# A change to a kernel

A Trainium2 kernel in raw Bass. Each change is traced through the code before it is run; then its result is given, and at the end why.

## The inputs

The reference program's inputs, by name, type and shape:

~~~text
x: float32 [256, 512]
src: int32 [4096]
dst: int32 [4096]
edge_weight: float32 [4096]
L0_gnn_W: float32 [512, 512]
L0_gnn_b: float32 [512]
L0_gnn_diffusion_weights: float32 [4]
L0_ffn_gw1: float32 [512, 256]
L0_ffn_gb1: float32 [256]
L0_ffn_gw2: float32 [256, 8]
L0_ffn_gb2: float32 [8]
L0_ffn_we1: float32 [8, 512, 1024]
L0_ffn_be1: float32 [8, 1024]
L0_ffn_we2: float32 [8, 1024, 512]
L0_ffn_be2: float32 [8, 512]
L1_gnn_weight: float32 [512, 512]
L1_gnn_bias: float32 [512]
L1_ffn_Wr: float32 [8, 512]
L1_ffn_W1: float32 [8, 64, 512]
L1_ffn_W2: float32 [8, 512, 64]
L2_gnn_alpha: float32 [1]
L2_gnn_beta: float32 [1]
L2_gnn_sigma: float32 [1]
L2_ffn_Wg: float32 [512, 16]
L2_ffn_bg: float32 [16]
L2_ffn_We: float32 [16, 512, 512]
L2_ffn_be: float32 [16, 512]
L3_gnn_W: float32 [512, 1024]
L3_gnn_b: float32 [512]
L3_ffn_Wr: float32 [512, 8]
L3_ffn_br: float32 [8]
L3_ffn_W1: float32 [8, 512, 64]
L3_ffn_b1: float32 [8, 64]
L3_ffn_W2: float32 [8, 64, 512]
L3_ffn_b2: float32 [8, 512]
~~~

## The kernel

This version passes the check below. Parts that the changes do not touch are left out, as marked.

~~~python
from contextlib import ExitStack
import concourse.bass as bass
from concourse import mybir
ALU = mybir.AluOpType
ACT = mybir.ActivationFunctionType
F32 = mybir.dt.float32
F32R = mybir.dt.float32r
BF16 = mybir.dt.bfloat16
I32 = mybir.dt.int32
U32 = mybir.dt.uint32
AX_X = mybir.AxisListType.X
P = 128
N = 256
NT = N // P
D = 512
DC = D // P
EDGES = 4096
EC = EDGES // P
EU = 4
HU = 8
EXPERTS = 8
H0 = 1024
HC = H0 // P
PIECES = HC // 2
LN_EPS = 1e-5
NORM_FLOOR = 1e-12
DIFFUSION_STEPS = 3
SMOOTH_STEPS = 10
GATES2 = 16
def build(nc, x, src, dst, edge_weight, L0_gnn_W, L0_gnn_b, L0_gnn_diffusion_weights, L0_ffn_gw1, L0_ffn_gb1,
# ... lines 31 to 34 left out
    with ExitStack() as ctx:
        def sb(name, shape, dt=F32):
            return ctx.enter_context(nc.sbuf_tensor(name, shape, dt))
        sems = {}
        def sig(name):
            if name not in sems:
                sems[name] = ctx.enter_context(nc.semaphore(name))
            return sems[name]
# ... lines 43 to 45 left out
        GIVEN = {
# ... lines 47 to 56 left out
        def at(stage, name, n):
            given = GIVEN[name]
            return sig(name), n + sum(k for s, k in given.items() if every.index(s) < every.index(stage))
        with ExitStack() as outside_experts:
            def early(name, shape):
                return outside_experts.enter_context(nc.sbuf_tensor(name, shape, F32))
            w0 = early("w0", [P, DC, D])
            w1_raw = early("w1_raw", [P, DC, D])
            loopT = early("loopT", [P, NT, N])
            loop = early("loop", [P, NT, N])
            loopTs = early("loopTs", [P, NT, N])
            twoT = early("twoT", [P, NT, N])
        w2_hi = sb("w2_hi", [P, PIECES, D], F32R)
        w2_lo = sb("w2_lo", [P, PIECES, D], F32R)
        hid_hi = sb("hid_hi", [P, HC, P], F32R)
        hid_lo = sb("hid_lo", [P, HC, P], F32R)
        X = sb("X", [P, NT, D])
        xn = sb("xn", [P, NT, D])
        xnT = sb("xnT", [P, DC, N])
        wide = sb("wide", [P, HC, N])
        halves = wide[:].rearrange("p k n -> p (k n)").rearrange("p (h t d) -> p h t d", h=2, t=NT)
        hid0 = wide[:, 0:HC // 2, :].rearrange("p k (h n) -> p (k h) n", n=P)
        spare = halves[:, 0]
        other = halves[:, 1]
        cur = sb("cur", [P, NT, D])
        acc = sb("acc", [P, NT, D])
        supT = sb("supT", [P, DC, N])
        gathT, gathT2 = (other[:, b, :].rearrange("p (c n) -> p c n", c=DC) for b in range(2))
        pickT = acc[:, 0, 0:N].rearrange("p (t n) -> p t n", t=NT)
        pickT2 = acc[:, 1, 0:N].rearrange("p (t n) -> p t n", t=NT)
        put2 = acc[:, 0, N:2 * N]
        y2 = cur[:, 0, :]
        touched = acc[:, 1, N:N + 8]
        put = sb("put", [P, 2, N], F32R)
        be1_now = sb("be1_now", [P, HC])
# ... lines 92 to 97 left out
        ident = sb("ident", [P, P])
        ones = sb("ones", [P, P])
        iota = sb("iota", [P, N], BF16)
# ... lines 101 to 109 left out
        hot_sr = sb("hot_sr", [P, EU, N], F32R)
        hot_dw = sb("hot_dw", [P, EU, 2 * N], F32R)
        cnt = sb("cnt", [P, NT, N])
        adj = sb("adj", [P, NT, N])
        adj_sum = sb("adj_sum", [P, NT])
        adj_inv = sb("adj_inv", [P, NT])
        wgt = sb("wgt", [P, NT, N])
        wgtT = sb("wgtT", [P, NT, N])
        mean_w = sb("mean_w", [P, NT, N])
        deg_inv = sb("deg_inv", [P, N])
        diff_w = sb("diff_w", [P, DIFFUSION_STEPS + 1])
        bias_rows = sb("bias_rows", [70, P])
        bias_cols = sb("bias_cols", [P, 70])
        gb2_b = sb("gb2_b", [P, EXPERTS])
# ... lines 124 to 152 left out
        cwT = sb("cwT", [EXPERTS, N])
        chosen = sb("chosen", [P, NT, EXPERTS], BF16)
        slot = sb("slot", [P, NT, EXPERTS])
        before = sb("before", [P, 4, 4 + EXPERTS])
        plan = sb("plan", [P, 2, EXPERTS], I32)
        off_diag = sb("off_diag", [P, NT, N])
        norm_diag = sb("norm_diag", [P, NT, P])
        cross = supT[:, 0:2, :]
        sim = supT[:, 2:4, :]
        sup = sb("sup", [P, NT, N])
        scaled, scaled2, poly = loop, loopT, twoT
        sc = sb("sc", [P, 16])
        norm = sb("norm", [P, NT])
        r2 = sb("r2", [P, NT])
        rb = sb("rb", [P, NT])
        meanT = sb("meanT", [P, DC])
# ... lines 169 to 184 left out
        PS = ctx.enter_context(nc.psum_tensor("PS", [P, 8, 512], F32))
        WARM = {'F0': 6, 'G0': 8, 'G1a': 8, 'G1b': 4, 'cwT': 5, 'G2a': 12, 'G2b': 12, 'F2a': 6, 'F2b': 10, 'F2c': 5, 'G3': 10}
        TR, OUT, SMALL, HID0, HID = 0, 2, 4, 4, 6
        YB, GB = 6, 7
# ... lines 189 to 191 left out
            def load(to, of, name):
                sp.dma_start(to, of).then_inc(sig(name), 16)
            def load_expert(e, u):
                load(we1_ring[u], L0_ffn_we1[bass.ds(e, 1)].rearrange("a (c p) n -> p (a c) n", p=P), f"ld_we1_slot{u}")
                load(we2_ring[u], L0_ffn_we2[bass.ds(e, 1)].rearrange("a (k p) n -> p (a k) n", p=P), f"ld_we2_slot{u}")
# ... lines 197 to 255 left out
        def _(pool):
            g = nc.gpsimd
            g.iota(iota[:], [[1, N]], base=0, channel_multiplier=0,
                   allow_small_or_imprecise_dtypes=True).then_inc(sig("const_iota"), 1)
            g.memset(ident[:], 0.0).then_inc(sig("pool_fill"), 1)
            g.memset(ones[:], 1.0).then_inc(sig("pool_fill"), 1)
            g.memset(neg_half[:], -0.5).then_inc(sig("pool_fill"), 1)
            pool.wait_ge(sig("pool_fill"), 3)
            g.affine_select(out=ident[:], in_=ident[:], compare_op=ALU.not_equal, fill=1.0, base=0,
                            pattern=[[-1, P]], channel_multiplier=1).then_inc(sig("const_ident"), 1)
            def inverse_std(s):
                for t in range(NT):
                    pool.wait_ge(*at(s, "var", t + 1))
                    g.tensor_scalar(rstd[:, t:t + 1], mv[:, t, 1:2], LN_EPS, None, ALU.add).then_inc(sig("var_eps"), 1)
                    pool.wait_ge(sig("var_eps"), NT * every.index(s) + t + 1)
                    g.tensor_tensor(rstd[:, t:t + 1], rstd[:, t:t + 1], neg_half[:, t:t + 1],
                                    ALU.pow).then_inc(sig("rstd"), 1)
# ... lines 273 to 276 left out
            g.memset(before[:], 0.0).then_inc(sig("const_upto"), 1)
            pool.wait_ge(sig("const_upto"), 1)
            g.affine_select(out=upto[:], in_=ones_b[:], compare_op=ALU.is_ge, fill=0.0, base=0,
                            pattern=[[1, P]], channel_multiplier=-1).then_inc(sig("const_upto"), 1)
            g.memset(spread[:], 1.0).then_inc(sig("const_spread"), 1)
            g.memset(off_diag[:], 1.0).then_inc(sig("const_mask"), 1)
            pool.wait_ge(sig("const_spread"), 1)
            g.affine_select(out=spread[:], in_=spread[:], compare_op=ALU.is_ge, fill=0.0, base=0,
                            pattern=[[1, D]], channel_multiplier=-64).then_inc(sig("const_spread"), 1)
            pool.wait_ge(sig("const_spread"), 2)
            g.affine_select(out=spread[:], in_=spread[:], compare_op=ALU.is_ge, fill=0.0, base=63,
                            pattern=[[-1, D]], channel_multiplier=64).then_inc(sig("const_spread"), 1)
            pool.wait_ge(sig("const_mask"), 1)
            for t in range(NT):
                g.affine_select(out=off_diag[:, t, :], in_=off_diag[:, t, :], compare_op=ALU.not_equal, fill=0.0,
                                base=t * P, pattern=[[-1, N]], channel_multiplier=1).then_inc(sig("const_mask"), 1)
            for s in ("F0", "G1", "F1", "G2"):
                inverse_std(s)
            pool.wait_ge(sig("G2_sumsq"), NT)
            g.tensor_scalar(rs[:], sm[:], NORM_FLOOR, None, ALU.max).then_inc(sig("G2_floored"), 1)
            pool.wait_ge(sig("G2_floored"), 1)
            g.tensor_tensor(rs[:], rs[:], neg_half[:], ALU.pow).then_inc(sig("G2_rnorm"), 1)
            for s in ("F2", "G3", "F3"):
                inverse_std(s)
        @block.vector
        def _(dve):
            v = nc.vector
            own = [0]
            def done(ins):
                own[0] += 1
                ins.then_inc(sig("dve_own"), 1)
                dve.wait_ge(sig("dve_own"), own[0])
            def row_stats(t):
                done(v.bn_stats(bn[:, t, :], X[:, t, :]))
                v.bn_aggr(mv[:, t, :], bn[:, t, :]).then_inc(sig("var"), 1)
            def normalise(s, t):
                dve.wait_ge(*at(s, "rstd", t + 1))
                v.tensor_scalar(xn[:, t, :], X[:, t, :], mv[:, t, 0:1], rstd[:, t:t + 1],
                                ALU.subtract, ALU.mult).then_inc(sig("xn"), 1)
            def norm_tile(s, t):
                row_stats(t)
                normalise(s, t)
# ... lines 319 to 351 left out
            def take_cwT(s, t):
                dve.wait_ge(*at(s, "cwT_ps", t + 1))
                v.tensor_copy(cwT[:, t * P:(t + 1) * P], PS[0:EXPERTS, SMALL + t, 0:P]).then_inc(sig("cwT"), 1)
            def take_support(s):
                dve.wait_ge(*at(s, "supT_ps", 1))
                v.tensor_copy(supT[:, 0:2, :], PS[:, TR, :]).then_inc(sig("supT0"), 1)
# ... lines 358 to 363 left out
            def one_hots(i):
                for u in range(HU):
                    v.tensor_scalar(hot_s8[:, bass.ds(i, 1), u], iota[:], ends8[:, 0, bass.ds(i, 1), u], None,
                                    ALU.is_equal)
                    v.tensor_scalar(hot_d8[:, bass.ds(i, 1), u], iota[:], ends8[:, 1, bass.ds(i, 1), u], None,
                                    ALU.is_equal).then_inc(sig("hot"), 1)
# ... lines 370 to 378 left out
            def take_h(t):
                dve.wait_ge(sig("G0_h"), t + 1)
                v.tensor_tensor(cur[:, t, :], PS[:, OUT + t, :], b0_b[:], ALU.add).then_inc(sig("G0_cur"), 1)
# ... lines 382 to 435 left out
                top2("F0", t, gb2_b, True)
            dve.wait_ge(sig("F0_place"), 1)
            place = PS[:, GB, 0:NT * EXPERTS].rearrange("p (t e) -> p t e", t=NT)
            done(v.tensor_tensor(slot[:], place, chosen[:], ALU.mult))
            v.tensor_scalar(before[:, 0, 4:4 + EXPERTS], PS[:, GB, 2 * EXPERTS:3 * EXPERTS], float(P), None, ALU.is_gt)
            done(v.tensor_scalar(slot[:], slot[:], -1.0, None, ALU.add))
            def pick_tokens(e):
                for t in range(NT):
                    ins = v.tensor_scalar(pickT[:, t, :], iota[:, 0:P], slot[:, t, bass.ds(e, 1)], None, ALU.is_equal)
                ins.then_inc(sig("F0_pickT"), 1)
            pick_tokens(0)
            for t in range(NT):
                take_cwT("F0", t)
            v.tensor_copy(plan[:, 0, :], before[:, 0, 4:4 + EXPERTS])
            done(v.tensor_tensor(before[:, 1, 4:4 + EXPERTS], before[:, 0, 3:3 + EXPERTS],
# ... lines 451 to 461 left out
            def weighted(g):
                for u in range(EU):
                    v.tensor_scalar(hot_sr[:, u, :], iota[:], ends[:, 0, bass.ds(g, 1), u], None, ALU.is_equal)
                    v.tensor_scalar(hot_dw[:, u, 0:N], iota[:], ends[:, 1, bass.ds(g, 1), u],
                                    hi[:, bass.ds(g, 1), u], ALU.is_equal, ALU.mult)
                    v.tensor_scalar(hot_dw[:, u, N:2 * N], iota[:], ends[:, 1, bass.ds(g, 1), u],
                                    lo[:, bass.ds(g, 1), u], ALU.is_equal, ALU.mult).then_inc(sig("hotw"), 1)
            weighted(0)
            dve.wait_ge(sig("F0_plan"), 1)
            def add_block(e):
                for t in range(NT):
                    ins = v.scalar_tensor_tensor(X[:, t, :], in0=PS[:, OUT + t, :], scalar=cw[:, t, bass.ds(e, 1)],
                                                 in1=X[:, t, :], op0=ALU.mult, op1=ALU.add)
                return ins
            def add_expert(e):
                dve.wait_ge(sig("F0_scattered"), e + 1)
                dve.wait_ge(sig("F0_added"), e + 1)
                add_block(e).then_inc(sig("F0_added"), 1)
            def weights_lo(u, k, e):
                dve.wait_ge(sig("F0_w2_hi"), e * HC + (k + 1))
                v.tensor_tensor(w2_lo[:, k % PIECES, :], we2_ring[u][:, k, :], w2_hi[:, k % PIECES, :].bitcast(F32),
                                ALU.subtract).then_inc(sig("F0_w2_lo"), 1)
            def hidden_lo(h, e):
                dve.wait_ge(sig("F0_hid_hi"), e * 2 + (h + 1))
                half = slice(h * HC // 2, (h + 1) * HC // 2)
                v.tensor_tensor(hid_lo[:, half, :], hid0[:, half, :], hid_hi[:, half, :].bitcast(F32),
                                ALU.subtract).then_inc(sig("F0_hid_lo"), 1)
            def expert(g, u, first=False, last=False):
                e = g * 2 + u
                second = dve.value_load(plan[0:1, 0, bass.ds(e, 1)], min_val=0, max_val=1)
                s = dve.value_load(plan[0:1, 1, bass.ds(e, 1)], min_val=0, max_val=EXPERTS)
                if not last:
                    dve.wait_ge(sig("F0_gath_ps"), e * 2 + 2)
                    pick_tokens(e + 1)
                for k in range(PIECES):
                    weights_lo(u, k, e)
                hidden_lo(0, e)
                if not first:
                    add_expert(e - 1)
                else:
                    for t in range(NT):
                        dve.wait_ge(*at("F0", "out", t + 1))
                        ins = v.tensor_tensor(X[:, t, :], PS[:, OUT + t, :], X[:, t, :], ALU.add)
                    ins.then_inc(sig("F0_added"), 1)
                hidden_lo(1, e)
                for k in range(PIECES, HC):
                    weights_lo(u, k, e)
                dve.wait_ge(sig("F0_w2_used"), e * HC + HC)
                dve.wait_ge(sig("F0_y_hi"), e + 1)
                v.tensor_tensor(y_lo[:], PS[:, YB, :], y_hi[:].bitcast(F32), ALU.subtract).then_inc(sig("F0_y_lo"), 1)
                with dve.If(second > 0):
                    for t in range(NT):
                        ins = v.tensor_scalar(pickT2[:, t, :], iota[:, P:2 * P], slot[:, t, bass.ds(e, 1)], None,
                                              ALU.is_equal)
                    ins.then_inc(sig("second_dve"), 1)
                    dve.wait_ge(sig("second_pe"), s * 5 + 5)
                    dve.wait_ge(sig("F0_added"), e + 1)
                    add_block(e).then_inc(sig("second_dve"), 1)
                    dve.wait_ge(sig("second_dve"), s * 2 + 2)
                    v.memset(touched, 0.0)
                if not last:
                    dve.wait_ge(sig("hotw_used"), e * EU + EU)
                    weighted(e + 1)
            expert(0, 0, first=True)
            expert(0, 1)
            with dve.Fori(1, EXPERTS // 2 - 1) as i:
                for u in range(2):
                    expert(i, u)
            for u in range(2):
                expert(EXPERTS // 2 - 1, u, last=u == 1)
            dve.wait_ge(sig("hotw_used"), EC)
            for t in range(NT):
                ins = v.tensor_copy(wgt[:, t, :], PS[:, TR + t, 0:N])
            done(ins)
            for t in range(NT):
                v.tensor_tensor(wgt[:, t, :], PS[:, TR + t, N:2 * N], wgt[:, t, :], ALU.add).then_inc(sig("wgt"), 1)
            add_expert(EXPERTS - 1)
            dve.wait_ge(sig("F0_added"), EXPERTS + 1)
            for t in range(NT):
                norm_tile("G1", t)
            dve.wait_ge(sig("ld_w1g"), 32)
            for t in range(NT):
                ins = v.tensor_tensor(X[:, t, :], X[:, t, :], b1_b[:], ALU.add)
            done(ins)
            take_support("G1")
            dve.wait_ge(sig("deg"), 1)
# ... lines 548 to 552 left out
            for t in range(NT):
                v.tensor_copy(wgtT[:, t, :], PS[:, 7, t * N:(t + 1) * N]).then_inc(sig("wgtT"), 1)
            v.tensor_copy(wr1T[:], PS[:, 6, N:N + DC * EXPERTS]).then_inc(sig("wr1T"), 1)
            for t in range(NT):
                dve.wait_ge(*at("G1", "out", t + 1))
                done(v.tensor_tensor(X[:, t, :], PS[:, OUT + t, :], X[:, t, :], ALU.add))
                norm_tile("F1", t)
# ... lines 560 to 574 left out
            for t in range(NT):
                dve.wait_ge(*at("F1", "out", t + 1))
                done(v.tensor_tensor(X[:, t, :], PS[:, OUT + t, :], X[:, t, :], ALU.add))
                norm_tile("G2", t)
# ... lines 579 to 679 left out
        def _(act):
            a = nc.scalar
            def take_transposed(s, t):
                act.wait_ge(*at(s, "xT", t + 1))
                of = PS[:, TR:TR + 2, :].rearrange("p b (c n) -> p (b c) n", c=2)[:, :, t * P:(t + 1) * P]
                a.activation(xnT[:, :, t * P:(t + 1) * P], of, ACT.Copy).then_inc(sig("xnT"), 1)
            def router_exp(s, t, softmax_of_two=False):
                act.wait_ge(*at(s, "neg_m", t + 1))
                a.activation(ex[:, t, 0:EXPERTS], lg[:, t, 0:EXPERTS], ACT.Exp, bias=neg_m[:, t:t + 1],
                             accum_out=sm[:, t:t + 1]).then_inc(sig("exp"), 1)
                if softmax_of_two:
                    act.wait_ge(sig("F0_gap"), t + 1)
                    a.activation(gap[:, t:t + 1], gap[:, t:t + 1], ACT.Exp).then_inc(sig("F0_gap_exp"), 1)
            def take_support(s):
                act.wait_ge(*at(s, "supT_ps", 2))
                a.activation(supT[:, 2:4, :], PS[:, TR + 1, :], ACT.Copy).then_inc(sig("supT1"), 1)
            def activate(s, t, func, bias):
                act.wait_ge(*at(s, "hidden", t + 1))
                if bias:
                    for k in range(DC):
                        ins = a.activation(wide[:, t * DC + k, 0:P], PS[:, HID + t, k * P:(k + 1) * P], func,
                                           bias=bias_cols[:, 66 + k:67 + k])
                else:
                    ins = a.activation(wide[:, t * DC:(t + 1) * DC, 0:P],
                                       PS[:, HID + t, :].rearrange("p (k n) -> p k n", k=DC), func)
                ins.then_inc(sig("act"), 1)
            for t in range(NT):
                take_transposed("G0", t)
            def gate(t):
                act.wait_ge(sig("F0_gate"), t + 1)
                for j in range(NT):
                    a.activation(wide[:, j, t * P:(t + 1) * P], PS[:, 6, (t * NT + j) * P:(t * NT + j + 1) * P], ACT.Relu,
                                 bias=bias_cols[:, 64 + j:65 + j]).then_inc(sig("F0_gate_act"), 1)
            for c in range(DC):
                act.wait_ge(sig("wT_ps"), c + 1)
                a.activation(w1T[:, c, :], PS[:, 4 + c, :], ACT.Copy).then_inc(sig("w1T"), 1)
            take_transposed("F0", 0)
            act.wait_ge(sig("bias_cols"), 1)
            gate(0)
            take_transposed("F0", 1)
            router_exp("F0", 0, True)
            gate(1)
            router_exp("F0", 1, True)
            for c in range(DC):
                act.wait_ge(sig("wT_ps"), DC + c + 1)
                a.activation(w2T[:, c, :], PS[:, c, :], ACT.Copy).then_inc(sig("w2T"), 1)
            be1_cols = bias_cols[:, 0:EXPERTS * HC].rearrange("p (g u k) -> p g u k", u=2, k=HC)
            plans = plan[:].rearrange("p a (g u) -> p a g u", u=2)
            gb = PS[:, GB, :].rearrange("p (c n) -> p c n", c=DC)
            def take_gathered(e, u):
                act.wait_ge(sig("F0_gath_ps"), e * 2 + 1)
                a.activation(put[:, u, :], PS[:, YB, 0:N], ACT.Copy).then_inc(sig("F0_gath"), 1)
                act.wait_ge(sig("F0_gath_ps"), e * 2 + 2)
                a.activation(gathT, gb, ACT.Copy).then_inc(sig("F0_gath"), 1)
            def weights_hi(g, u, k, first=False):
                if not first:
                    act.wait_ge(sig("F0_w2_used"), (g * 2 + u) * HC + (k - PIECES + 1))
                a.activation(w2_hi[:, k % PIECES, :], we2_ring[u][:, k, :], ACT.Copy).then_inc(sig("F0_w2_hi"), 1)
            def expert(g, u, first=False, last=False):
                e = g * 2 + u
                second = act.value_load(plans[0:1, 0, bass.ds(g, 1), u], min_val=0, max_val=1)
                s = act.value_load(plans[0:1, 1, bass.ds(g, 1), u], min_val=0, max_val=EXPERTS)
                def gelu(k, bias, name):
                    a.activation(hid0[:, k, :], PS[:, HID0 + k // 4, (k % 4) * P:(k % 4 + 1) * P], ACT.Gelu,
                                 bias=bias).then_inc(sig(name), 1)
                act.wait_ge(sig(f"ld_we2_slot{u}"), g * 16 + 16)
                for k in range(PIECES):
                    weights_hi(g, u, k, first)
                for k in range(HC):
                    if k % 4 == 0:
                        act.wait_ge(sig("F0_hidden"), e * 2 + (k // 4 + 1))
                    gelu(k, be1_cols[:, bass.ds(g, 1), u, k], "F0_act")
                    if k % 4 == 3:
                        act.wait_ge(sig("F0_act"), e * HC + (k + 1))
                        half = slice(k - 3, k + 1)
                        a.activation(hid_hi[:, half, :], hid0[:, half, :], ACT.Copy).then_inc(sig("F0_hid_hi"), 1)
                if not last:
                    take_gathered(e + 1, (u + 1) % 2)
                for k in range(PIECES, HC):
                    weights_hi(g, u, k)
                act.wait_ge(sig("F0_w2_used"), e * HC + HC)
                a.activation(y_hi[:], PS[:, YB, :], ACT.Copy).then_inc(sig("F0_y_hi"), 1)
                with act.If(second > 0):
                    a.activation(be1_now[:], be1_cols[:, bass.ds(g, 1), u, :], ACT.Copy).then_inc(sig("second_act"), 1)
                    act.wait_ge(sig("second_pe"), s * 5 + 1)
                    a.activation(put2, PS[:, HID0, 0:N], ACT.Copy)
                    a.activation(gathT2, gb, ACT.Copy).then_inc(sig("second_act"), 1)
                    act.wait_ge(sig("second_act"), s * (HC + 3) + 1)
                    for k in range(HC):
                        if k % 4 == 0:
                            act.wait_ge(sig("second_pe"), s * 5 + (k // 4 + 2))
                        gelu(k, be1_now[:, k:k + 1], "second_act")
                    act.wait_ge(sig("second_pe"), s * 5 + 4)
                    a.activation(y2, PS[:, YB, :], ACT.Copy).then_inc(sig("second_act"), 1)
            take_gathered(0, 0)
            act.wait_ge(sig("F0_plan"), 1)
            expert(0, 0, first=True)
            expert(0, 1)
            with act.Fori(1, EXPERTS // 2 - 1) as i:
                for u in range(2):
                    expert(i, u)
# ... lines 781 to 794 left out
            for t in range(NT):
                act.wait_ge(sig("G2_masked"), t + 1)
                a.activation(sup[:, t, :], sim[:, t, :], ACT.Exp, scale=sc[:, 3:4]).then_inc(sig("G2_simexp"), 1)
            def take_w3T(k):
                act.wait_ge(sig("w3T_ps"), k + 1)
                a.activation(w3T[:, k, :], PS[:, 4 + k % 4, :], ACT.Copy).then_inc(sig("w3T"), 1)
            for k in range(4):
                take_w3T(k)
# ... lines 803 to 819 left out
        def _(pe):
            mm = nc.tensor.matmul
            turn = nc.tensor.transpose
            def transposes(s, t):
                pe.wait_ge(*at(s, "xn", t + 1))
                if t:
                    pe.wait_ge(*at(s, "xnT", t))
                for c in range(DC):
                    ins = turn(PS[:, TR + c // 2, (c % 2) * N + t * P:(c % 2) * N + (t + 1) * P],
                               xn[:, t, c * P:(c + 1) * P], ident[:])
                ins.then_inc(sig("xT"), 1)
            def xnT_ready(s, t):
                pe.wait_ge(*at(s, "xnT", t + 1))
            def project(t, lhsT, w, name="out", more=False, first=True):
                for c in range(DC):
                    ins = mm(PS[:, OUT + t, :], lhsT(c, t), w[:, c, :], start=first and c == 0,
                             stop=not more and c == DC - 1)
                if not more:
                    ins.then_inc(sig(name), 1)
            def of_xnT(c, t):
                return xnT[:, c, t * P:(t + 1) * P]
            def of_supT(c, t):
                return supT[:, c, t * P:(t + 1) * P]
            def of_wide(c, t):
                return wide[:, t * DC + c, 0:P]
            def logits(t, lhsT, w, chunks):
                for c in range(chunks):
                    ins = mm(PS[:, SMALL + t, 0:EXPERTS], lhsT(c, t), w[:, c, :], start=c == 0, stop=c == chunks - 1)
                ins.then_inc(sig("logits"), 1)
            def transpose_cw(s, t):
                pe.wait_ge(*at(s, "cw", t + 1))
                turn(PS[0:EXPERTS, SMALL + t, 0:P], cw[:, t, :], ident[:]).then_inc(sig("cwT_ps"), 1)
            def aggregate(m):
                for c in range(DC):
                    for t in range(NT):
                        ins = mm(PS[:, TR + c // 2, (c % 2) * N:(c % 2 + 1) * N], xn[:, t, c * P:(c + 1) * P], m[:, t, :],
                                 start=t == 0, stop=t == NT - 1)
                    if c % 2 == 1:
                        ins.then_inc(sig("supT_ps"), 1)
            def graph_step(lhsT, z, bank, name, ready):
                for t in range(NT):
                    for k in range(NT):
                        if t == 0:
                            ready(k)
                        ins = mm(PS[:, bank + t, :], lhsT[:, k, t * P:(t + 1) * P], z[:, k, :],
                                 start=k == 0, stop=k == NT - 1)
                    ins.then_inc(sig(name), 1)
            def keep_warm(n, bank):
                for _ in range(n):
                    mm(PS[:, bank, 0:P], ones[:], ones[:], start=True, stop=True)
# ... lines 870 to 873 left out
            def count_edges(g, first=False, last=False):
                for u in range(HU):
                    pe.wait_ge(sig("hot"), g * HU + (u + 1))
                    for t in range(NT):
                        ins = mm(PS[:, 4 + t, 0:N],
                                 hot_s8[:, bass.ds(g, 1), u, t * P:(t + 1) * P].rearrange("p a n -> p (a n)"),
                                 hot_d8[:, bass.ds(g, 1), u].rearrange("p a n -> p (a n)"),
                                 start=first and u == 0, stop=last and u == HU - 1)
                return ins
            def project_h(t):
                xnT_ready("G0", t)
                pe.wait_ge(sig("ld_w0"), 16)
                project(t, of_xnT, w0, "G0_h")
# ... lines 887 to 944 left out
                mm(cols, ones_b[:], chosen[:, 0, :], start=True, stop=False)
                ins = mm(cols, (upto, ones_b)[k][:], chosen[:, 1, :], start=False, stop=True)
            ins.then_inc(sig("F0_place"), 1)
            for t in range(NT):
                transpose_cw("F0", t)
            plans = plan[:].rearrange("p a (g u) -> p a g u", u=2)
            def gather(picks):
                for c in range(DC):
                    for t in range(NT):
                        ins = mm(PS[:, GB, c * P:(c + 1) * P], xn[:, t, c * P:(c + 1) * P], picks[:, t, :],
                                 start=t == 0, stop=t == NT - 1)
                return ins
            def turn_picks(bank, picks):
                for t in range(NT):
                    ins = turn(PS[:, bank, t * P:(t + 1) * P], picks[:, t, :], ident[:])
                return ins
            def gather_expert(e):
                pe.wait_ge(sig("F0_pickT"), e + 1)
                turn_picks(YB, pickT).then_inc(sig("F0_gath_ps"), 1)
                gather(pickT).then_inc(sig("F0_gath_ps"), 1)
            def hidden_units(u, tokens, name):
                for k in range(HC):
                    for c in range(DC):
                        ins = mm(PS[:, HID0 + k // 4, (k % 4) * P:(k % 4 + 1) * P],
                                 we1_ring[u][:, c, k * P:(k + 1) * P], tokens[:, c, :], start=c == 0, stop=c == DC - 1)
                    if k % 4 == 3:
                        ins.then_inc(sig(name), 1)
            def scatter(e, u):
                pe.wait_ge(sig("F0_y_hi"), e + 1)
                pe.wait_ge(sig("F0_y_lo"), e + 1)
                pe.wait_ge(sig("F0_added"), e + 1)
                for t in range(NT):
                    for part, of in enumerate((y_hi, y_lo)):
                        ins = mm(PS[:, OUT + t, :], put[:, u, t * P:(t + 1) * P], of[:], start=part == 0, stop=part == 1)
                ins.then_inc(sig("F0_scattered"), 1)
            def expert(g, u, first=False, last=False):
                e = g * 2 + u
                second = pe.value_load(plans[0:1, 0, bass.ds(g, 1), u], min_val=0, max_val=1)
                s = pe.value_load(plans[0:1, 1, bass.ds(g, 1), u], min_val=0, max_val=EXPERTS)
                pe.wait_ge(sig(f"ld_we1_slot{u}"), g * 16 + 16)
                pe.wait_ge(sig("F0_gath"), e * 2 + 2)
                if first:
                    pe.wait_ge(*at("F0", "cwT", NT))
                    pe.wait_ge(sig("w2T"), DC)
                hidden_units(u, gathT, "F0_hidden")
                if not first:
                    pe.wait_ge(sig("hotw"), e * EU + 1)
                    scatter(e - 1, (u + 1) % 2)
                else:
                    pe.wait_ge(sig("ld_be2"), 16)
                    for t in range(NT):
                        mm(PS[:, OUT + t, :], cwT[:, t * P:(t + 1) * P], be2_sb[:], start=True,
                           stop=True).then_inc(sig("out"), 1)
                if not last:
                    gather_expert(e + 1)
                    pe.wait_ge(sig("F0_gath"), e * 2 + 3)
                for k in range(HC):
                    if k % 4 == 0:
                        pe.wait_ge(sig("F0_hid_hi"), e * 2 + (k // 4 + 1))
                    pe.wait_ge(sig("F0_w2_hi"), e * HC + (k + 1))
                    mm(PS[:, YB, :], hid_hi[:, k, :], w2_hi[:, k % PIECES, :], start=k == 0, stop=False)
                    pe.wait_ge(sig("F0_w2_lo"), e * HC + (k + 1))
                    mm(PS[:, YB, :], hid_hi[:, k, :], w2_lo[:, k % PIECES, :], start=False, stop=False)
                    if k % 4 == 0:
                        pe.wait_ge(sig("F0_hid_lo"), e * 2 + (k // 4 + 1))
                    mm(PS[:, YB, :], hid_lo[:, k, :], w2_hi[:, k % PIECES, :], start=False,
                       stop=k == HC - 1).then_inc(sig("F0_w2_used"), 1)
                with pe.If(second > 0):
                    keep_warm(WARM['F0'], HID0)
                    pe.wait_ge(sig("second_dve"), s * 2 + 1)
                    if not last:
                        pe.wait_ge(sig("F0_gath"), e * 2 + 4)
                    turn_picks(HID0, pickT2)
                    gather(pickT2).then_inc(sig("second_pe"), 1)
                    pe.wait_ge(sig("second_act"), s * (HC + 3) + 2)
                    hidden_units(u, gathT2, "second_pe")
                    pe.wait_ge(sig("F0_y_hi"), e + 1)
                    pe.wait_ge(sig("F0_y_lo"), e + 1)
                    for k in range(HC):
                        pe.wait_ge(sig("second_act"), s * (HC + 3) + (k + 3))
                        ins = mm(PS[:, YB, :], hid0[:, k, :], we2_ring[u][:, k, :], start=k == 0, stop=k == HC - 1)
                    ins.then_inc(sig("second_pe"), 1)
                    pe.wait_ge(sig("second_act"), s * (HC + 3) + (HC + 3))
                    pe.wait_ge(sig("F0_added"), e + 1)
                    for t in range(NT):
                        ins = mm(PS[:, OUT + t, :], put2[:, t * P:(t + 1) * P], y2, start=True, stop=True)
                    ins.then_inc(sig("second_pe"), 1)
                for j in range(EU):
                    pe.wait_ge(sig("hotw"), e * EU + (j + 1))
                    for t in range(NT):
                        ins = mm(PS[:, TR + t, :], hot_sr[:, j, t * P:(t + 1) * P], hot_dw[:, j, :],
                                 start=first and j == 0, stop=last and j == EU - 1)
                    ins.then_inc(sig("hotw_used"), 1)
            gather_expert(0)
            pe.wait_ge(sig("F0_plan"), 1)
            expert(0, 0, first=True)
            expert(0, 1)
            with pe.Fori(1, EXPERTS // 2 - 1) as i:
                for u in range(2):
                    expert(i, u)
            for u in range(2):
                expert(EXPERTS // 2 - 1, u, last=u == 1)
            pe.wait_ge(sig("ld_wr1"), 16)
            pe.wait_ge(sig("F0_y_hi"), EXPERTS)
            pe.wait_ge(sig("F0_y_lo"), EXPERTS)
            for c in range(DC):
                turn(PS[:, 6, N + c * EXPERTS:N + (c + 1) * EXPERTS], wr_rows[:, c * P:(c + 1) * P],
                     ident[0:EXPERTS, 0:EXPERTS])
            for t in range(NT):
                ins = mm(PS[:, 6, 0:N], ones[:], cnt[:, t, :], start=t == 0, stop=t == NT - 1)
            ins.then_inc(sig("deg"), 1)
            pe.wait_ge(sig("wgt"), NT)
            scatter(EXPERTS - 1, 1)
            keep_warm(WARM['G1a'], 4)
            for t in range(NT):
                for k in range(NT):
                    ins = turn(PS[:, 7, t * N + k * P:t * N + (k + 1) * P], wgt[:, k, t * P:(t + 1) * P], ident[:])
            ins.then_inc(sig("wgtT_ps"), 1)
            pe.wait_ge(*at("G1", "xn", 1))
            keep_warm(WARM['G1b'], 4)
            pe.wait_ge(*at("G1", "xn", NT))
            aggregate(wgt)
            pe.wait_ge(*at("G1", "supT0", 1))
            pe.wait_ge(*at("G1", "supT1", 1))
            pe.wait_ge(sig("ld_w1g"), 32)
            for t in range(NT):
                project(t, of_supT, w1g)
            def small_experts(s, wr, w1, w2, b2):
                def hidden(t):
                    for k in range(DC):
                        for c in range(DC):
                            ins = mm(PS[:, HID + t, k * P:(k + 1) * P], w1[:, c, k * P:(k + 1) * P], of_xnT(c, t),
                                     start=c == 0, stop=c == DC - 1)
                    ins.then_inc(sig("hidden"), 1)
                def spread_weights(t):
                    pe.wait_ge(*at(s, "cwT", t + 1))
                    for k in range(DC):
                        ins = mm(PS[:, TR + t, k * P:(k + 1) * P], spread[:, k * P:(k + 1) * P],
                                 cwT[:, t * P:(t + 1) * P], start=True, stop=True)
                    ins.then_inc(sig("spread"), 1)
# ... lines 1085 to 1117 left out
            def transpose_w3(k):
                for c in range(DC):
                    ins = turn(PS[:, 4 + k % 4, c * P:(c + 1) * P], w3_raw[:, c, k * P:(k + 1) * P], ident[:])
                ins.then_inc(sig("w3T_ps"), 1)
# ... lines 1122 to 1185 left out
_INS = ['x', 'src', 'dst', 'edge_weight', 'L0_gnn_W', 'L0_gnn_b', 'L0_gnn_diffusion_weights', 'L0_ffn_gw1',
# ... lines 1187 to 1190 left out
def kernel(**inputs):
# ... lines 1192 to 1197 left out
    for name in _INS:
        a = _np.ascontiguousarray(inputs[name])
        arrays[f"in_{name}_dram"] = a
        args.append(nc.dram_tensor(f"in_{name}_dram", a.shape, _mybir.dt.from_np(a.dtype), kind="ExternalInput").ap())
    args.append(nc.dram_tensor("out_dram", (N, D), F32, kind="ExternalOutput").ap())
# ... lines 1203 to 1206 left out
~~~

## The check

Each version is built for the chip and then run in the instruction-level simulator with its race detector on. The run must end, and the outputs must be finite and agree with the reference within bounds. A version can fail by a data race, a semaphore race, a deadlock, NaN or inf, wrong values, a read of memory that it has not written, or a refusal by the build. The simulator fills memory that was never written with NaN and refuses most reads of bytes that still belong to an earlier tile.

## Change 1, to the kernel above

~~~diff
--- before.py
+++ after.py
@@ -66,10 +66,15 @@
             loop = early("loop", [P, NT, N])
             loopTs = early("loopTs", [P, NT, N])
             twoT = early("twoT", [P, NT, N])
+            supT = early("supT", [P, DC, N])
+            wgtT = early("wgtT", [P, NT, N])
+            sup = early("sup", [P, NT, N])
         w2_hi = sb("w2_hi", [P, PIECES, D], F32R)
         w2_lo = sb("w2_lo", [P, PIECES, D], F32R)
         hid_hi = sb("hid_hi", [P, HC, P], F32R)
         hid_lo = sb("hid_lo", [P, HC, P], F32R)
+        xn_hi = sb("xn_hi", [P, NT, D], F32R)
+        xn_lo = sb("xn_lo", [P, NT, D], F32R)
         X = sb("X", [P, NT, D])
         xn = sb("xn", [P, NT, D])
         xnT = sb("xnT", [P, DC, N])
@@ -80,9 +85,9 @@
         other = halves[:, 1]
         cur = sb("cur", [P, NT, D])
         acc = sb("acc", [P, NT, D])
-        supT = sb("supT", [P, DC, N])
-        gathT, gathT2 = (other[:, b, :].rearrange("p (c n) -> p c n", c=DC) for b in range(2))
-        pickT = acc[:, 0, 0:N].rearrange("p (t n) -> p t n", t=NT)
+        gathT = other.rearrange("p t (c u n) -> p (t c) u n", c=2, u=2)
+        gathT2 = cur[:, 1, :].rearrange("p (c n) -> p c n", c=DC)
+        pickT = sb("pickT", [P, NT, 2, P], F32R)
         pickT2 = acc[:, 1, 0:N].rearrange("p (t n) -> p t n", t=NT)
         put2 = acc[:, 0, N:2 * N]
         y2 = cur[:, 0, :]
@@ -114,7 +119,6 @@
         adj_sum = sb("adj_sum", [P, NT])
         adj_inv = sb("adj_inv", [P, NT])
         wgt = sb("wgt", [P, NT, N])
-        wgtT = sb("wgtT", [P, NT, N])
         mean_w = sb("mean_w", [P, NT, N])
         deg_inv = sb("deg_inv", [P, N])
         diff_w = sb("diff_w", [P, DIFFUSION_STEPS + 1])
@@ -159,7 +163,6 @@
         norm_diag = sb("norm_diag", [P, NT, P])
         cross = supT[:, 0:2, :]
         sim = supT[:, 2:4, :]
-        sup = sb("sup", [P, NT, N])
         scaled, scaled2, poly = loop, loopT, twoT
         sc = sb("sc", [P, 16])
         norm = sb("norm", [P, NT])
@@ -290,7 +293,12 @@
             for t in range(NT):
                 g.affine_select(out=off_diag[:, t, :], in_=off_diag[:, t, :], compare_op=ALU.not_equal, fill=0.0,
                                 base=t * P, pattern=[[-1, N]], channel_multiplier=1).then_inc(sig("const_mask"), 1)
-            for s in ("F0", "G1", "F1", "G2"):
+            inverse_std("F0")
+            pool.wait_ge(sig("F0_parts"), NT)
+            for t in range(NT):
+                g.tensor_tensor(xn_lo[:, t, :], xn[:, t, :], xn_hi[:, t, :].bitcast(F32),
+                                ALU.subtract).then_inc(sig("F0_parts"), 1)
+            for s in ("G1", "F1", "G2"):
                 inverse_std(s)
             pool.wait_ge(sig("G2_sumsq"), NT)
             g.tensor_scalar(rs[:], sm[:], NORM_FLOOR, None, ALU.max).then_inc(sig("G2_floored"), 1)
@@ -439,9 +447,12 @@
             done(v.tensor_tensor(slot[:], place, chosen[:], ALU.mult))
             v.tensor_scalar(before[:, 0, 4:4 + EXPERTS], PS[:, GB, 2 * EXPERTS:3 * EXPERTS], float(P), None, ALU.is_gt)
             done(v.tensor_scalar(slot[:], slot[:], -1.0, None, ALU.add))
-            def pick_tokens(e):
-                for t in range(NT):
-                    ins = v.tensor_scalar(pickT[:, t, :], iota[:, 0:P], slot[:, t, bass.ds(e, 1)], None, ALU.is_equal)
+            slots = slot[:].rearrange("p t (g u) -> p t g u", u=2)
+            def pick_tokens(g):
+                for t in range(NT):
+                    for u in range(2):
+                        ins = v.tensor_scalar(pickT[:, t, u, :], iota[:, 0:P], slots[:, t, bass.ds(g, 1), u], None,
+                                              ALU.is_equal)
                 ins.then_inc(sig("F0_pickT"), 1)
             pick_tokens(0)
             for t in range(NT):
@@ -490,9 +501,9 @@
                 e = g * 2 + u
                 second = dve.value_load(plan[0:1, 0, bass.ds(e, 1)], min_val=0, max_val=1)
                 s = dve.value_load(plan[0:1, 1, bass.ds(e, 1)], min_val=0, max_val=EXPERTS)
-                if not last:
-                    dve.wait_ge(sig("F0_gath_ps"), e * 2 + 2)
-                    pick_tokens(e + 1)
+                if u == 1 and not last:
+                    dve.wait_ge(sig("F0_turned"), e + 1)
+                    pick_tokens(g + 1)
                 for k in range(PIECES):
                     weights_lo(u, k, e)
                 hidden_lo(0, e)
@@ -529,16 +540,19 @@
                     expert(i, u)
             for u in range(2):
                 expert(EXPERTS // 2 - 1, u, last=u == 1)
+            v.memset(touched, 0.0).then_inc(sig("F0_over"), 1)
+            add_expert(EXPERTS - 1)
+            dve.wait_ge(sig("F0_added"), EXPERTS + 1)
+            for t in range(NT):
+                row_stats(t)
             dve.wait_ge(sig("hotw_used"), EC)
             for t in range(NT):
                 ins = v.tensor_copy(wgt[:, t, :], PS[:, TR + t, 0:N])
             done(ins)
+            normalise("G1", 0)
             for t in range(NT):
                 v.tensor_tensor(wgt[:, t, :], PS[:, TR + t, N:2 * N], wgt[:, t, :], ALU.add).then_inc(sig("wgt"), 1)
-            add_expert(EXPERTS - 1)
-            dve.wait_ge(sig("F0_added"), EXPERTS + 1)
-            for t in range(NT):
-                norm_tile("G1", t)
+            normalise("G1", 1)
             dve.wait_ge(sig("ld_w1g"), 32)
             for t in range(NT):
                 ins = v.tensor_tensor(X[:, t, :], X[:, t, :], b1_b[:], ALU.add)
@@ -705,6 +719,9 @@
                 ins.then_inc(sig("act"), 1)
             for t in range(NT):
                 take_transposed("G0", t)
+            def split_xn(t):
+                act.wait_ge(*at("F0", "xn", t + 1))
+                a.activation(xn_hi[:, t, :], xn[:, t, :], ACT.Copy).then_inc(sig("F0_parts"), 1)
             def gate(t):
                 act.wait_ge(sig("F0_gate"), t + 1)
                 for j in range(NT):
@@ -718,6 +735,8 @@
             gate(0)
             take_transposed("F0", 1)
             router_exp("F0", 0, True)
+            split_xn(0)
+            split_xn(1)
             gate(1)
             router_exp("F0", 1, True)
             for c in range(DC):
@@ -725,12 +744,14 @@
                 a.activation(w2T[:, c, :], PS[:, c, :], ACT.Copy).then_inc(sig("w2T"), 1)
             be1_cols = bias_cols[:, 0:EXPERTS * HC].rearrange("p (g u k) -> p g u k", u=2, k=HC)
             plans = plan[:].rearrange("p a (g u) -> p a g u", u=2)
-            gb = PS[:, GB, :].rearrange("p (c n) -> p c n", c=DC)
-            def take_gathered(e, u):
-                act.wait_ge(sig("F0_gath_ps"), e * 2 + 1)
-                a.activation(put[:, u, :], PS[:, YB, 0:N], ACT.Copy).then_inc(sig("F0_gath"), 1)
-                act.wait_ge(sig("F0_gath_ps"), e * 2 + 2)
-                a.activation(gathT, gb, ACT.Copy).then_inc(sig("F0_gath"), 1)
+            def take_gathered(g):
+                for h in range(2):
+                    act.wait_ge(sig("F0_gath_ps"), g * 2 + (h + 1))
+                    a.activation(gathT[:, 2 * h:2 * h + 2], PS[:, (GB, HID0)[h], :].rearrange("p (c u n) -> p c u n", c=2, u=2),
+                                 ACT.Copy).then_inc(sig("F0_gath"), 1)
+            def take_put(e, u):
+                act.wait_ge(sig("F0_turned"), e + 1)
+                a.activation(put[:, u, :], PS[:, YB, 0:N], ACT.Copy).then_inc(sig("F0_put"), 1)
             def weights_hi(g, u, k, first=False):
                 if not first:
                     act.wait_ge(sig("F0_w2_used"), (g * 2 + u) * HC + (k - PIECES + 1))
@@ -753,8 +774,10 @@
                         act.wait_ge(sig("F0_act"), e * HC + (k + 1))
                         half = slice(k - 3, k + 1)
                         a.activation(hid_hi[:, half, :], hid0[:, half, :], ACT.Copy).then_inc(sig("F0_hid_hi"), 1)
+                if u == 1 and not last:
+                    take_gathered(g + 1)
                 if not last:
-                    take_gathered(e + 1, (u + 1) % 2)
+                    take_put(e + 1, (u + 1) % 2)
                 for k in range(PIECES, HC):
                     weights_hi(g, u, k)
                 act.wait_ge(sig("F0_w2_used"), e * HC + HC)
@@ -763,7 +786,7 @@
                     a.activation(be1_now[:], be1_cols[:, bass.ds(g, 1), u, :], ACT.Copy).then_inc(sig("second_act"), 1)
                     act.wait_ge(sig("second_pe"), s * 5 + 1)
                     a.activation(put2, PS[:, HID0, 0:N], ACT.Copy)
-                    a.activation(gathT2, gb, ACT.Copy).then_inc(sig("second_act"), 1)
+                    a.activation(gathT2, PS[:, GB, :].rearrange("p (c n) -> p c n", c=DC), ACT.Copy).then_inc(sig("second_act"), 1)
                     act.wait_ge(sig("second_act"), s * (HC + 3) + 1)
                     for k in range(HC):
                         if k % 4 == 0:
@@ -771,7 +794,8 @@
                         gelu(k, be1_now[:, k:k + 1], "second_act")
                     act.wait_ge(sig("second_pe"), s * 5 + 4)
                     a.activation(y2, PS[:, YB, :], ACT.Copy).then_inc(sig("second_act"), 1)
-            take_gathered(0, 0)
+            take_gathered(0)
+            take_put(0, 0)
             act.wait_ge(sig("F0_plan"), 1)
             expert(0, 0, first=True)
             expert(0, 1)
@@ -948,20 +972,18 @@
             for t in range(NT):
                 transpose_cw("F0", t)
             plans = plan[:].rearrange("p a (g u) -> p a g u", u=2)
-            def gather(picks):
+            def gather_pair(g):
+                pe.wait_ge(sig("F0_pickT"), g + 1)
                 for c in range(DC):
-                    for t in range(NT):
-                        ins = mm(PS[:, GB, c * P:(c + 1) * P], xn[:, t, c * P:(c + 1) * P], picks[:, t, :],
-                                 start=t == 0, stop=t == NT - 1)
+                    for k, (part, t) in enumerate((part, t) for part in (xn_hi, xn_lo) for t in range(NT)):
+                        ins = mm(PS[:, (GB, HID0)[c // 2], (c % 2) * 2 * P:(c % 2 + 1) * 2 * P],
+                                 part[:, t, c * P:(c + 1) * P], pickT[:, t, :, :], start=k == 0, stop=k == 2 * NT - 1)
+                    if c % 2 == 1:
+                        ins.then_inc(sig("F0_gath_ps"), 1)
+            def turn_picks(bank, u):
+                for t in range(NT):
+                    ins = turn(PS[:, bank, t * P:(t + 1) * P], pickT[:, t, u, :].bitcast(F32), ident[:])
                 return ins
-            def turn_picks(bank, picks):
-                for t in range(NT):
-                    ins = turn(PS[:, bank, t * P:(t + 1) * P], picks[:, t, :], ident[:])
-                return ins
-            def gather_expert(e):
-                pe.wait_ge(sig("F0_pickT"), e + 1)
-                turn_picks(YB, pickT).then_inc(sig("F0_gath_ps"), 1)
-                gather(pickT).then_inc(sig("F0_gath_ps"), 1)
             def hidden_units(u, tokens, name):
                 for k in range(HC):
                     for c in range(DC):
@@ -970,6 +992,7 @@
                     if k % 4 == 3:
                         ins.then_inc(sig(name), 1)
             def scatter(e, u):
+                pe.wait_ge(sig("F0_put"), e + 1)
                 pe.wait_ge(sig("F0_y_hi"), e + 1)
                 pe.wait_ge(sig("F0_y_lo"), e + 1)
                 pe.wait_ge(sig("F0_added"), e + 1)
@@ -979,14 +1002,21 @@
                 ins.then_inc(sig("F0_scattered"), 1)
             def expert(g, u, first=False, last=False):
                 e = g * 2 + u
+                def edges(j0, j1):
+                    for j in range(j0, j1):
+                        pe.wait_ge(sig("hotw"), e * EU + (j + 1))
+                        for t in range(NT):
+                            ins = mm(PS[:, TR + t, :], hot_sr[:, j, t * P:(t + 1) * P], hot_dw[:, j, :],
+                                     start=first and j == 0, stop=last and j == EU - 1)
+                        ins.then_inc(sig("hotw_used"), 1)
                 second = pe.value_load(plans[0:1, 0, bass.ds(g, 1), u], min_val=0, max_val=1)
                 s = pe.value_load(plans[0:1, 1, bass.ds(g, 1), u], min_val=0, max_val=EXPERTS)
                 pe.wait_ge(sig(f"ld_we1_slot{u}"), g * 16 + 16)
-                pe.wait_ge(sig("F0_gath"), e * 2 + 2)
+                if u == 0:
+                    pe.wait_ge(sig("F0_gath"), g * 2 + 2)
                 if first:
-                    pe.wait_ge(*at("F0", "cwT", NT))
                     pe.wait_ge(sig("w2T"), DC)
-                hidden_units(u, gathT, "F0_hidden")
+                hidden_units(u, gathT[:, :, u, :], "F0_hidden")
                 if not first:
                     pe.wait_ge(sig("hotw"), e * EU + 1)
                     scatter(e - 1, (u + 1) % 2)
@@ -995,9 +1025,13 @@
                     for t in range(NT):
                         mm(PS[:, OUT + t, :], cwT[:, t * P:(t + 1) * P], be2_sb[:], start=True,
                            stop=True).then_inc(sig("out"), 1)
+                edges(0, EU // 2)
+                if u == 1 and not last:
+                    pe.wait_ge(sig("F0_act"), e * HC + HC // 2)
+                    gather_pair(g + 1)
                 if not last:
-                    gather_expert(e + 1)
-                    pe.wait_ge(sig("F0_gath"), e * 2 + 3)
+                    turn_picks(YB, (u + 1) % 2).then_inc(sig("F0_turned"), 1)
+                    pe.wait_ge(sig("F0_put"), e + 2)
                 for k in range(HC):
                     if k % 4 == 0:
                         pe.wait_ge(sig("F0_hid_hi"), e * 2 + (k // 4 + 1))
@@ -1010,12 +1044,16 @@
                     mm(PS[:, YB, :], hid_lo[:, k, :], w2_hi[:, k % PIECES, :], start=False,
                        stop=k == HC - 1).then_inc(sig("F0_w2_used"), 1)
                 with pe.If(second > 0):
-                    keep_warm(WARM['F0'], HID0)
                     pe.wait_ge(sig("second_dve"), s * 2 + 1)
                     if not last:
-                        pe.wait_ge(sig("F0_gath"), e * 2 + 4)
-                    turn_picks(HID0, pickT2)
-                    gather(pickT2).then_inc(sig("second_pe"), 1)
+                        pe.wait_ge(sig("F0_gath"), g * 2 + (2, 4)[u])
+                    for t in range(NT):
+                        turn(PS[:, HID0, t * P:(t + 1) * P], pickT2[:, t, :], ident[:])
+                    for c in range(DC):
+                        for t in range(NT):
+                            ins = mm(PS[:, GB, c * P:(c + 1) * P], xn[:, t, c * P:(c + 1) * P], pickT2[:, t, :],
+                                     start=t == 0, stop=t == NT - 1)
+                    ins.then_inc(sig("second_pe"), 1)
                     pe.wait_ge(sig("second_act"), s * (HC + 3) + 2)
                     hidden_units(u, gathT2, "second_pe")
                     pe.wait_ge(sig("F0_y_hi"), e + 1)
@@ -1029,13 +1067,11 @@
                     for t in range(NT):
                         ins = mm(PS[:, OUT + t, :], put2[:, t * P:(t + 1) * P], y2, start=True, stop=True)
                     ins.then_inc(sig("second_pe"), 1)
-                for j in range(EU):
-                    pe.wait_ge(sig("hotw"), e * EU + (j + 1))
-                    for t in range(NT):
-                        ins = mm(PS[:, TR + t, :], hot_sr[:, j, t * P:(t + 1) * P], hot_dw[:, j, :],
-                                 start=first and j == 0, stop=last and j == EU - 1)
-                    ins.then_inc(sig("hotw_used"), 1)
-            gather_expert(0)
+                edges(EU // 2, EU)
+            pe.wait_ge(*at("F0", "cwT", NT))
+            pe.wait_ge(sig("F0_parts"), 2 * NT)
+            gather_pair(0)
+            turn_picks(YB, 0).then_inc(sig("F0_turned"), 1)
             pe.wait_ge(sig("F0_plan"), 1)
             expert(0, 0, first=True)
             expert(0, 1)
@@ -1044,18 +1080,17 @@
                     expert(i, u)
             for u in range(2):
                 expert(EXPERTS // 2 - 1, u, last=u == 1)
+            pe.wait_ge(sig("F0_over"), 1)
+            scatter(EXPERTS - 1, 1)
             pe.wait_ge(sig("ld_wr1"), 16)
-            pe.wait_ge(sig("F0_y_hi"), EXPERTS)
-            pe.wait_ge(sig("F0_y_lo"), EXPERTS)
             for c in range(DC):
                 turn(PS[:, 6, N + c * EXPERTS:N + (c + 1) * EXPERTS], wr_rows[:, c * P:(c + 1) * P],
                      ident[0:EXPERTS, 0:EXPERTS])
             for t in range(NT):
                 ins = mm(PS[:, 6, 0:N], ones[:], cnt[:, t, :], start=t == 0, stop=t == NT - 1)
             ins.then_inc(sig("deg"), 1)
+            keep_warm(WARM['G1a'], 4)
             pe.wait_ge(sig("wgt"), NT)
-            scatter(EXPERTS - 1, 1)
-            keep_warm(WARM['G1a'], 4)
             for t in range(NT):
                 for k in range(NT):
                     ins = turn(PS[:, 7, t * N + k * P:t * N + (k + 1) * P], wgt[:, k, t * P:(t + 1) * P], ident[:])
~~~

### Trace

1. The diff in order.
- Allocation: `supT`, `wgtT` and `sup` become `early`. New `xn_hi`, `xn_lo` and `pickT` (F32R). `gathT` takes all of `other`, and `gathT2` moves to `cur[:, 1]`.
- Pool: `xn_lo` from `xn - xn_hi`, semaphore `F0_parts`.
- DVE: `pick_tokens(g)` fills a pair and waits on `F0_turned`. The tail adds `F0_over` and puts `add_expert` and `row_stats` before the `wgt` copies.
- ACT: `split_xn`. `take_gathered(g)` reads banks 7 and 4. `take_put` reads bank 6 and counts `F0_put`.
- PE: `gather_pair`, `turn_picks(bank, u)`, a `F0_put` wait in `scatter`, edges split in two, a changed second pass, a reordered prologue and tail.

2. Do the moved buffers collide? The old early block is 8192+8192+4*2048 = 24576 bytes per partition, and the block after it (`w2_hi`, `w2_lo`, `hid_hi`, `hid_lo`) is 8192+8192+4096+4096 = 24576. Both grow by 8192. `xn_hi` then lies on `supT`, and `xn_lo` on `wgtT` and `sup`. The last reads of `xn_hi` and `xn_lo` are in `gather_pair(3)`, in expert 5. `supT` and `wgtT` are rewritten in G1 after `supT_ps` and `wgtT_ps`, which PE raises later; matmuls complete in program order per the Trainium skill's page "TensorE: Matmul & The Clock Gate". Ordered. Net growth elsewhere is 2048 bytes for `pickT`; the total cannot be formed.

3. Who writes `xn_hi` and `xn_lo` before the read? ACT makes `F0_parts` 1 and 2. Pool waits for 2 and subtracts, reaching 4. PE waits for `2 * NT` = 4. Pool cannot satisfy its own wait, so the count is unambiguous. `split_xn` waits on `xn`. The Pool operands are all SBUF, as that engine needs.

4. Shapes. `other` is [P, 2, 512] and 512 = 2*2*128, so `gathT` is [P, 4, 2, 128]. `gathT[:, 2h:2h+2]` matches each bank view [P, 2, 2, 128]. `gather_pair` puts c=0,1 in bank 7 and c=2,3 in bank 4, at columns 0 or 256, with 256 columns of moving data [2, 128]. Each column group finishes before the next `start` in its bank, so clearing the bits there loses nothing. `slots[:, t, bass.ds(g, 1), u]` is [P, 1]. No mismatch of counts.

5. `pickT` reuse. `pick_tokens(0)` gives `F0_pickT` 1, enough for `gather_pair(0)`. In expert 1 (g=0, u=1) DVE waits `F0_turned` >= 2. The prologue turn gives 1 and expert 0's turn gives 2, after which both halves have been read. `pick_tokens(1)` gives 2, and `gather_pair(1)` waits for 2. In expert 5, DVE waits for 6 and PE has reached 6 by the end of expert 4's turns. Expert 7 does neither. No cycle.

6. Banks 7 and 4 under `gather_pair(g + 1)`. In expert 1 PE waits `F0_act` >= 8+4 = 12, so the bank 4 gelus have read. Bank 7 was read by `take_gathered(g)`, and `F0_gath` >= 2g+2 was waited at u=0. A second pass in expert (g, 0) leaves bank 7 read before its `second_act` wait passes. A second pass in (g, 1) waits `F0_gath` >= 2g+4. The first `gather_pair(0)` into bank 4 overlays the `cwT` transposes; `pe.wait_ge(*at("F0", "cwT", NT))` now stands before it. ACT overwrites `gathT` only after `F0_gath_ps`, later on PE than `hidden_units` for u=1. These hold.

7. Bank 6 (`YB`), the one the removed wait also guarded. Formerly `take_gathered` copied `put` and then `gathT`, each incrementing `F0_gath`, and PE's `F0_gath` >= `e * 2 + 2` covered both reads. Now `F0_gath` counts only the two `gathT` copies. The `put` copy is `a.activation(put[:, u, :], PS[:, YB, 0:N], ACT.Copy).then_inc(sig("F0_put"), 1)`. Where does PE learn that it has finished before the next turn into bank 6?

8. Middle trip, e=2. Expert 1 already waited `F0_put` >= 3 after its turn, and `scatter(1, 1)` waits `F0_put` >= 2 along with `F0_y_hi` and `F0_y_lo` >= 2. The turn for expert 3 then overwrites bank 6 safely. Last turn, e=6: expert 5 has waited for 7. Both are ordered.

9. First trip, e=0. PE issues `turn_picks(YB, 0)` in the prologue, making `F0_turned` 1. ACT runs `take_gathered(0)`, then `take_put(0, 0)`, reading bank 6. PE then passes, in order: `F0_plan` >= 1, `ld_we1_slot0` >= 16, `F0_gath` >= 2, `w2T` >= 4, `ld_be2` >= 16, `hotw` >= 1 and 2. Then comes `turn_picks(YB, 1)`, which writes bank 6 columns 0:256, and only afterwards `pe.wait_ge(sig("F0_put"), e + 2)`. `scatter` is skipped because `first` is true, and the `F0_act` wait applies only to u=1.

10. Can one of those waits carry the copy's completion indirectly? `F0_gath` 2 is raised by the activation before `take_put`, and `w2T` earlier still. `hotw` 1 and 2 come from DVE's `weighted(0)`. The DMA loads are of inputs; their issuing code is left out. `F0_plan`'s producer is left out too, but the printed `F0_put` waits are all on PE, and ACT's next increments after the copy are `F0_w2_hi`, `F0_act` and the like, in expert 0, which itself follows ACT's `F0_plan` wait. No printed path runs from the copy to the turn.

11. So ACT's read of bank 6 and PE's write of the same 256 columns are unordered. `hidden_units` gives time in practice, but time is not an edge. The Trainium skill's page "PSUM — Partial Sum Buffer" says TensorE writing and ScalarE reading one bank and quadrant at once is a collision that hardware does not arbitrate, so a semaphore must guard it. The later `F0_put` >= 2 wait proves nothing about the first copy preceding the write.

12. `put` slots: `take_put(e + 1)` rewrites the slot that `scatter(e - 1)` read, but ACT waits `F0_turned` >= e+2, raised after that scatter. Closed.

13. Tail counts. `F0_added` is 8 after expert 7; `scatter(7, 1)` waits for 8 and `add_expert(7)` makes 9, matching `EXPERTS + 1`. `F0_put` reaches 8. `F0_over` follows DVE's second-pass add, which was waited on through `second_dve`. `hotw_used` reaches 32 = `EC` before that scatter. `row_stats` precedes Pool's `rstd`, and `normalise` waits for it. `wgt` is raised without needing anything later on PE. No hang.

14. Edges: `edges(0, 2)` in expert 0 starts banks 0 and 1 after the `w2T` wait, so ACT has left them. Order and flags stay first to last.

15. Weighing: one fault stands, in expert 0, with no ordering edge on any schedule. The detector is forecast to report bank 6, ACT's `put` copy against PE's turn for expert 1. The counts foresee no deadlock, and no value fault was found ahead of it.

Verdict before the run: it fails with a data race (chance of passing: 8 in 100).

### Result

The version failed with a data race.

~~~text
PsumBankConflict: PSUM bank conflict (core 0): PE WRITE(PS) and the earlier Activation READ(PS) both use PSUM bank 6, partitions 0-31, and nothing orders them: the earlier instruction is Activation instruction #25 and engine PE is only synchronized with Activation instructions through #24.
Prior Instruction I-1791 : ACT Activation wait:S[F0_turned]>=1 out=[dt.float32r@put_set:[[512, 128], [1, 256]]] in=[dt.float32@PS_set+3072:[[4096, 128], [1, 256]], 0, 1, 0] func=ActivationFunctionType.Copy  update:S[F0_put]++1
Current Instruction I-3054 :  PE Matmult out=[dt.float32@PS_set+3072:[[4096, 128], [1, 128]]] in=[dt.float32@ident_set:[[128, 128], [1, 128]], dt.float32@pickT_set+128:[[512, 128], [1, 128]]] start_tensor_calc=True stop_tensor_calc=True is_transpose=True tile_size=(128, 128) tile_position=(0, 0) 
~~~

## Trying a fix

Steps 9 to 11 found this: Activation #25 is `take_put(0, 0)`, and PE, synchronized through #24, writes bank 6 in expert 0's `turn_picks`. PE must wait for `F0_put` 1 before that turn; later turns follow the previous expert's `F0_put` wait, so only the `first` branch needs it.

~~~diff
--- before.py
+++ after.py
@@ -1022,4 +1022,5 @@
                     scatter(e - 1, (u + 1) % 2)
                 else:
+                    pe.wait_ge(sig("F0_put"), 1)
                     pe.wait_ge(sig("ld_be2"), 16)
                     for t in range(NT):
~~~

`F0_put` reaches 1 only when the first copy has finished reading bank 6, so the turn now follows it. That copy needs `F0_turned` 1, raised in the prologue, and precedes ACT's `F0_plan` wait, so no cycle arises. Counts and space stay as they were. The remaining risk is a second fault behind the first, perhaps in overlaid buffers whose earlier uses are left out; the printed orderings make a pass likely. Chance of passing: 84 in 100.

The patched version passed the check.

The run confirms that one wait orders the first copy before the second turn and that no second fault lay behind it in this check; the patched version was not run on a chip. The patch cures the fault. Its wait stands in the `first` branch after `hidden_units`, so those matmuls may still overlap the copy. Every part of the change is kept.

## Why change 1 failed

The deciding rule is on the Trainium skill's page "PSUM — Partial Sum Buffer": a TensorE write and a ScalarE read of one bank and quadrant need a semaphore between them. Before the change `put` was copied under `F0_gath` ahead of `gathT`, so PE's `F0_gath` >= 2 covered it. That page says the chip does not arbitrate, raises `PSUM_COLLISION` and mostly returns wrong data to a colliding reader. A chip is exposed whenever the two overlap; `hidden_units` in between makes that less likely (not run).

The trace in hindsight. Steps 7, 9 and 10 decided it, and they hold. Step 10 left open whether `F0_plan`, whose producer is left out, carried the copy; the message settles that it did not. Step 2 misplaces one number, on which nothing turned: 2048 bytes is the net growth of the whole, since outside the overlaid blocks `pickT` adds 2048 while `supT`, `wgtT` and `sup` take 8192 away. Only the first trip is open, as step 8 implies: expert 1 waits for `F0_put` >= 3 and expert 5 for 7. The patched version leaves the other lines unchanged, so the check also accepts the overlay of step 2, the `pickT` reuse of step 5 and the tail of step 13.

To carry over. When a copy out of a PSUM bank is moved to a semaphore of its own, list every later access by another engine, reads included, to that bank and quadrant and find before each a wait that covers the copy, on the new semaphore or on another raised after the copy. Do the first trip separately where a `first` flag skips the block that holds the wait.
